# A change to a kernel

A Trainium2 kernel in raw Bass. Each change is traced through the code before it is run; then its result is given, and at the end why.

## The kernel

This version passes the check below. Parts that the changes do not touch are left out, as marked.

~~~python
from contextlib import ExitStack
import numpy as np
import concourse.bass as bass
from concourse import mybir
F32 = mybir.dt.float32
F32R = mybir.dt.float32r
ALU = mybir.AluOpType
ACT = mybir.ActivationFunctionType
AX_X = mybir.AxisListType.X
C = 64
PATCH = 16
SIDE = 14
TOK = SIDE * SIDE
CH = TOK // 2
G = 4
PAIR = 2 * TOK
IMG_ROW = 64
HALF_PX = PATCH // 2
QUADS = 8
HEADS = 8
EXPERTS = 8
EP = EXPERTS // 2
HCH = 2 * EXPERTS
LH, LR, LD = 8, 4, 32
# ... lines 25 to 28 left out
LN = {"a": 3, "m": 4, "3": 3, "4": 3, "5": 3, "6": 3}
# ... lines 30 to 35 stand in the diff
    if isinstance(value, int) and value <= 0:
        return
    eng.wait_ge(sem, value)
def wait_apart(eng, waits, sem, value):
    at_least(eng, sem, value)
    if not isinstance(value, int):
        eng.sem_inc(waits, 1)
class Links:
    def __init__(self, eng, sem, j, n):
        self.eng, self.sem, self.base, self.n, self.k = eng, sem, j * n, n, 0
    def mark(self, ins):
        self.k += 1
        ins.then_inc(self.sem, 1)
    def wait(self):
        self.eng.wait_ge(self.sem, self.base + self.k)
    def link(self, ins):
        self.mark(ins)
# ... lines 53 to 60 stand in the diff
    NP = B // 2
    with ExitStack() as ctx:
# ... lines 63 to 66 left out
        bank = [ctx.enter_context(nc.psum_tensor(f"bank{i}", [128, 512], F32)) for i in range(8)]
        v_dram = nc.dram_tensor("v_scratch", (NP, 2, C, TOK), F32, kind="Internal").ap()
        ctx_dram = nc.dram_tensor("ctx_scratch", (NP, 2, TOK, HEADS * C), F32, kind="Internal").ap()
        ident = sb("ident", [128, 128])
# ... lines 71 to 76 left out
        half = sb("half", [CH, G])
# ... lines 78 to 82 left out
        w1_hi = sb("w1_hi", [128, HCH, 128], F32R)
        w1_lo = sb("w1_lo", [128, HCH, 128], F32R)
        w2_t = sb("w2_t", [128, EP, 2, 128])
        wqk_hi, wqk_lo = sb("wqk_hi", [128, 64], F32R), sb("wqk_lo", [128, 64], F32R)
        wxa = sb("wxa", [128, 2, C + 1])
        wx_dup = sb("wx_dup", [128, 2, 2 * C])
        bdq, bdk = sb("bdq", [128, 2, 32]), sb("bdk", [128, 2, 32])
        bdv = sb("bdv", [128, 128])
        vt = sb("vt", [128, 2, C + 1])
        u_w = sb("u_w", [C + 1, LH, C])
        q_bias = sb("q_bias", [CH, 32])
        k_bias = sb("k_bias", [32, 1])
        m1_hi, m1_lo = sb("m1_hi", [128, 256], F32R), sb("m1_lo", [128, 256], F32R)
        f1_hi, f1_lo = sb("f1_hi", [128, 256], F32R), sb("f1_lo", [128, 256], F32R)
        m1_bias = sb("m1_bias", [128, 2])
        wr_hi, wr_lo = sb("wr_hi", [128, CH], F32R), sb("wr_lo", [128, CH], F32R)
        m2_w, f2_w = sb("m2_w", [128, 2, C]), sb("f2_w", [128, 2, C])
        tok_b = sb("tok_b", [128, 1])
        g1_dup, g2_dup = sb("g1_dup", [128, 1]), sb("g2_dup", [128, 1])
        g1_aug = sb("g1_aug", [C + 1, 1])
        ln1b, ln2b = sb("ln1b", [C, 1]), sb("ln2b", [C, 1])
        bx_c = sb("bx_c", [128, 2])
        mb1_c, fb1_c = sb("mb1_c", [128, 2]), sb("fb1_c", [128, 2])
# ... lines 106 to 108 left out
        bo_b, mb2_b, fb2_b = sb("bo_b", [CH, C]), sb("mb2_b", [CH, C]), sb("fb2_b", [CH, C])
        br_b = sb("br_b", [CH, 1])
        wk_dup = sb("wk_dup", [C, 128])
        wv_n, wg_n = sb("wv_n", [C, 2 * C]), sb("wg_n", [EXPERTS, 2 * C])
        wx_n = sb("wx_n", [C, 256])
        wo1_n = sb("wo1_n", [128, 2, C])
        q1_n, k1_n, v1_n = sb("q1_n", [128, LR]), sb("k1_n", [128, LR]), sb("v1_n", [128, LD])
        m1_n, f1_n = sb("m1_n", [128, 256]), sb("f1_n", [128, 256])
        wr_n = sb("wr_n", [128, 1])
        h = sb("h", [CH, NP, G, C])
        x_sb = sb("x_sb", [128, SIDE, SIDE * PATCH])
# ... lines 120 to 136 left out
        prob_t = [sb(f"prob_t{c}", [128, 2 * HEADS * CH]) for c in range(2)]
        ctx_sb = [sb(f"ctx_sb{c}", [CH, HEADS * C]) for c in range(2)]
# ... lines 139 to 146 stand in the diff
        gs = sb("gs", [CH, G, EXPERTS])
# ... lines 148 to 157 left out
        x_m, x_l1, x_l2, x_l3 = (x_parts[:, k * PAIR:(k + 1) * PAIR] for k in range(4))
        turned = prob_t[0][0:CH, 0:3 * G * 2 * C].rearrange("p (k g d c) -> p k g d c", k=3, g=G, d=2)
        y_m, y_2, x4 = (turned[:, k] for k in range(3))
        tie_w = prob_t[1][0:CH, 0:G * TOK].rearrange("p (g t) -> p g t", g=G)
        w_b = prob_t[1][0:CH, G * TOK:G * TOK + PAIR]
        base3 = prob_t[1][0:CH, G * TOK + PAIR:G * TOK + PAIR + G * C].rearrange("p (g c) -> p g c", g=G)
        fx, h4, o_t, o_sb = (ctx_sb[k // 2][:, :].rearrange("p (k g c) -> p k g c", k=2, g=G)[:, k % 2] for k in range(4))
        hid2, hid3 = (ctx_r[0][m][:, :, :].rearrange("p (k m) t -> p k (m t)", k=2) for m in range(2))
# ... lines 166 to 179 left out
        w_i = sb("w_i", [CH, G])
        rank_w = sb("rank_w", [CH, G])
        w_sel = sb("w_sel", [CH, G])
        S = {}
# ... lines 184 to 190 stand in the diff
             "v_written v_ld0 v_ld1 g_ready g_kept scores_ready max_ready exp_done pt_ready pt_dve pt_act "
             "pv_ready pv_kept back_ready ctx_norm ctx_wr0 ctx_wr1 ctx_ld00 ctx_ld01 ctx_ld10 ctx_ld11 wo_ready wo_sum wo_turned wo_added recip_done")
        sems("sp_waits pe_waits dve_waits")
        sems("xm_t xm_hi xm_split gate_ready gate_link gate_exp comb_ready comb_stored cb_ready cb_stored ff1_ready "
# ... lines 195 to 197 left out
        sems("l2_xt l2_hi l2_split l2_ff l2_gelu l2_out l2_h4 l2_base")
        sems("l3_xt l3_hi l3_split l3_w l3_wb l3_wi l3_wis l3_rank l3_ff l3_gelu l3_out l3_t l3_mul l3_fin l3_base "
             "l3_stored")
        v_ld = (S["v_ld0"], S["v_ld1"])
        x_ld = (S["x_ld0"], S["x_ld1"])
# ... lines 203 to 209 stand in the diff
        def g_cols(g):
            c, m = g // 2, g % 2
            return slice(m * TOK + c * CH, m * TOK + (c + 1) * CH)
# ... lines 213 to 217 left out
        def free_slot(eng, kind, j, k):
            s = slot_of(kind, j, k) - 2
            while s >= -len(SLOTS):
                n, what = s // len(SLOTS), SLOTS[s % len(SLOTS)]
                before = n + (what[0] == "g")
                if 0 <= before < NP:
                    if what[0] == "g":
                        eng.wait_ge(S["g_kept"], 4 * before + 2 * int(what[1]) + 2)
                    else:
# ... lines 227 to 249 stand in the diff
                L.append((f1_n[k * C:(k + 1) * C, :], a["L1_ffn_w1"]))
                L.append((wr_n[k * C:(k + 1) * C, :], a["L1_ffn_wr"]))
# ... lines 252 to 269 left out
            L.append((fb1_c[:, :], a["L1_ffn_b1"].rearrange("(k p) -> p k", k=2)))
            L.append((f2_w[:, :, :], a["L1_ffn_w2"].rearrange("(k p) o -> p k o", k=2)))
# ... lines 272 to 292 stand in the diff
                sp.dma_start(ctx_dram[j, m, c * CH:(c + 1) * CH, :], ctx_sb[c][:, :]).then_inc(ctx_wr[c], 16)
            def read_ctx(j, m):
                for c in range(2):
                    wait_apart(sp, S["sp_waits"], ctx_wr[c], 16 * (2 * j + m + 1))
                at_least(sp, S["wo_ready"], j - 1)
                src = ctx_dram[j, m].rearrange("s n -> (s n)").rearrange("(k p t) -> p k t", k=4, t=TOK)
# ... lines 299 to 302 left out
            def read_v(j, m):
                wait_apart(sp, S["sp_waits"], S["v_written"], 16 * (j + 1))
                wait_apart(sp, S["sp_waits"], S["pv_ready"], 4 * j - 2 + 2 * m)
                src = v_dram[j, m].rearrange("o s -> (o s)").rearrange("(k p d) -> p k d", k=2, d=C)
                sp.dma_start(v_tok[:, m, :, :], src).then_inc(v_ld[m], 16)
            def body1(i, live):
                def at(lag, step, *args):
                    if live(lag):
                        step(i - lag, *args)
                at(4, write_ctx, 3)
                at(3, write_ctx, 0)
                at(3, read_v, 1)
# ... lines 315 to 323 stand in the diff
            for j in range(0, NP):
                sp.wait_ge(S["l3_fin"], j + 1)
                for c in range(2):
                    dst = out.rearrange("(j m) (c p) d -> j c p m d", m=2, c=2)[j, c]
                    sp.dma_start(dst, o_sb[:, 2 * c:2 * c + 2, :]).then_inc(S["l3_stored"], 16)
            sp.wait_ge(S["l3_stored"], 32 * NP)
        @block.gpsimd
        def _(pool):
# ... lines 332 to 355 left out
            def norm_apply(j, n):
                tt = nc.gpsimd.tensor_tensor
                scale = rstd[n][:, :].unsqueeze(2).to_broadcast([CH, G, C])
                pool.wait_ge(S[f"pow_{n}"], POW[n] * j + 2)
                if n == "3":
                    at_least(pool, S["l1_x3b"], j)
                    at_least(pool, S["ln_4"], LN["4"] * j)
                    dst = x3
                else:
                    at_least(pool, S["ln_m"], LN["m"] * j)
                    dst = centred
                tt(dst[:, :, :], h[:, j], mv[n][:, :, 0:1].to_broadcast([CH, G, C]),
                   ALU.subtract).then_inc(S[f"pow_{n}"], 1)
                pool.wait_ge(S[f"pow_{n}"], POW[n] * j + 3)
                if n == "3":
                    tt(x3[:, :, :], x3[:, :, :], scale, ALU.mult).then_inc(S["ln_3"], 1)
# ... lines 372 to 377 stand in the diff
                pool.wait_ge(S["l3_base"], j + 1)
                at_least(pool, S["l3_stored"], 32 * j)
                nc.gpsimd.tensor_tensor(o_sb[:, :, :], o_t[:, :, :], base3[:, :, :], ALU.add).then_inc(S["l3_fin"], 1)
            pool.wait_ge(S["consts_ready"], 14)
            def spread_x(j, k):
                m, half = k // 2, k % 2
                pool.wait_ge(x_ld[m], 48 * (j + 1))
                if k == 0:
# ... lines 386 to 393 stand in the diff
                def at(lag, step, *args):
                    if live(lag):
                        step(i - lag, *args)
                at(1, rstd_pow, "a")
                at(0, spread_x, 0)
# ... lines 399 to 405 stand in the diff
                if ep > 1:
                    pool.wait_ge(S["prod_sum"], 3 * j + ep - 1)
                nc.gpsimd.tensor_tensor(prod[:, 0, :], prod[:, 0, :], prod[:, ep, :],
                                        ALU.add).then_inc(S["prod_sum"], 1)
# ... lines 410 to 434 left out
                def at(lag, step, *args):
                    if live(lag):
                        step(i - lag, *args)
# ... lines 438 to 454 left out
        def _(pe):
            pe.wait_ge(S["w_first"], 16 * N_FIRST)
            pe.wait_ge(S["consts_ready"], 14)
            def begin(name, *needs):
                at_least(pe, S["setup_done"], idx[name] - 7)
                for n in needs:
                    pe.wait_ge(S["setup_done"], idx[n] + 1)
            def done(ins):
                ins.then_inc(S["setup_mm"], 1)
            def mm(o, l, r, start=True, stop=True):
                return nc.tensor.matmul(o, l, r, start=start, stop=stop)
            def flat(t):
                return t[:, :, :, :].rearrange("p g k c -> p g (k c)")
# ... lines 468 to 481 left out
            begin("wo")
            for k in range(4):
# ... lines 484 to 544 stand in the diff
            def tok_part(j, q0, q1):
                if q0 == 0:
                    pe.wait_ge(S["x_spread"], 4 * (j + 1))
# ... lines 548 to 561 left out
            def turn_norm(y, o, ln, j, ready):
                pe.wait_ge(S[ln], LN[ln[3:]] * (j + 1))
                for g in range(G):
                    last = nc.tensor.transpose(o[:, g_cols(g)], y[:, g, 0:2 * C], ident[0:CH, 0:CH])
                last.then_inc(S[ready], 1)
# ... lines 567 to 641 left out
            def body1(i, live):
                def at(lag, step, *args):
                    if live(lag):
                        step(i - lag, *args)
# ... lines 646 to 687 left out
                at(2, weigh_v, 1)
# ... lines 689 to 695 stand in the diff
                    o = bank[4][0:CH, PAIR + g * EXPERTS:PAIR + (g + 1) * EXPERTS]
                    mm(o, x_m[:, g_cols(g)], wg_hi[:, :], start=True, stop=False)
# ... lines 698 to 704 left out
            def spread_gate(j, ep):
                if ep == 0:
                    pe.wait_ge(S["comb_stored"], j + 1)
                else:
                    pe.wait_ge(S["cb_stored"], EP * j + ep)
                mm(bank[4][:, 0:PAIR], pick_r[:, ep, :], comb_t[:, :]).then_inc(S["cb_ready"], 1)
            def ff1(j, u):
                for q in (2 * u, 2 * u + 1):
# ... lines 713 to 719 stand in the diff
                    at_least(pe, S["moe_added"], j)
                at_least(pe, S["prod_done"], EP * j + ep - 1)
# ... lines 722 to 778 left out
            def mlp_in(j, k, b, start, ready, gelu, hi, lo, x):
                if k == 0:
                    pe.wait_ge(S[start], j + 1)
                else:
                    pe.wait_ge(S[gelu], 2 * j + 1)
                mm2(bank[b][:, 0:PAIR], hi[:, k * 128:(k + 1) * 128], lo[:, k * 128:(k + 1) * 128],
                    x[:, :]).then_inc(S[ready], 1)
            def mlp_out(j, b, gelu, hid_t, w, ready):
                pe.wait_ge(S[gelu], 2 * j + 2)
                for g in range(G):
                    for k in range(2):
                        last = mm(bank[b][0:CH, g * C:(g + 1) * C], hid_t[:, k, g_cols(g)], w[:, k, :],
                                  start=(k == 0), stop=(k == 1))
# ... lines 792 to 802 stand in the diff
                turn_norm(flat(y_m), bank[4], "ln_m", j, "xm_t")
# ... lines 804 to 806 left out
            def turn_l2(j):
                at_least(pe, S["l2_h4"], j)
# ... lines 809 to 815 stand in the diff
            def l2_in(j, k):
                mlp_in(j, k, 6, "l2_split", "l2_ff", "l2_gelu", m1_hi, m1_lo, x_l2)
# ... lines 818 to 826 stand in the diff
                        step(i - lag, *args)
# ... lines 828 to 831 left out
# ... lines 832 to 837 stand in the diff
# ... lines 838 to 840 left out
# ... lines 841 to 849 stand in the diff
# ... lines 850 to 862 left out
# ... lines 863 to 877 stand in the diff
                nc.scalar.activation(dst[:, :], bank[b][:, 0:PAIR], ACT.Copy).then_inc(S[hi], 1)
# ... lines 879 to 916 left out
            def body1(i, live):
                def at(lag, step, *args):
                    if live(lag):
                        step(i - lag, *args)
                at(3, exps, 1, 2)
                at(3, exps, 1, 3)
                at(3, exps, 2, 0)
                at(3, store_probs, 1, 1)
                at(3, exps, 2, 1)
                at(2, store_xt)
                at(3, exps, 2, 2)
                at(3, exps, 2, 3)
                at(3, store_probs, 1, 3)
                at(2, store_g, 0)
                at(2, store_g, 1)
                at(3, store_probs, 2, 1)
                at(3, exps, 3, 0)
                at(3, exps, 3, 1)
                at(2, store_g, 2)
                at(2, store_g, 3)
                at(3, store_probs, 2, 3)
                at(3, store_probs, 3, 1)
                at(3, exps, 3, 2)
                at(3, exps, 3, 3)
                at(2, exps, 0, 0)
                at(2, exps, 0, 1)
                at(3, store_probs, 3, 3)
                at(5, store_h1)
                at(2, exps, 0, 2)
                at(2, store_probs, 0, 1)
                at(2, exps, 0, 3)
                at(2, exps, 1, 0)
# ... lines 949 to 961 stand in the diff
                at_least(act, S["cb_ready"], EP * j)
                nc.scalar.activation(comb_t[:, :], bank[4][0:C, 0:PAIR], ACT.Copy).then_inc(S["comb_stored"], 1)
            def store_gate(j, ep):
                act.wait_ge(S["cb_ready"], EP * j + ep + 1)
# ... lines 966 to 984 left out
# ... lines 985 to 991 stand in the diff
                if k == 0:
                    at_least(act, S[out_sem], j)
                nc.scalar.activation(hid_t[:, k, :], bank[b][:, 0:PAIR], func,
                                     bias=bias[:, k:k + 1]).then_inc(S[done], 1)
# ... lines 996 to 1002 stand in the diff
                hi_part(j, x_l1, 5, "l1_xt", "l1_hi", "l1_q", j)
# ... lines 1004 to 1010 stand in the diff
                        step(i - lag, *args)
# ... lines 1012 to 1033 left out
                at(0, relu, 5)
# ... lines 1035 to 1040 stand in the diff
                at(0, store_gate, 1)
# ... lines 1042 to 1047 left out
        def _(dve):
            V = nc.vector
# ... lines 1050 to 1056 stand in the diff
            zero.mark(V.memset(comb2[:], 0.0))
            zero.mark(V.memset(n3[:, :, 2 * C:2 * C + 1], 1.0))
            zero.mark(V.memset(g1_aug[C:C + 1, :], 1.0))
            zero.wait()
# ... lines 1061 to 1063 left out
            def start(name):
                dve.wait_ge(S["setup_mm"], idx[name] + 1)
            def finish(ins):
                ins.then_inc(S["setup_done"], 1)
            def split(hi, lo, src, scalar):
                zero.link(V.tensor_scalar(hi, src, scalar, None, ALU.mult))
                return V.scalar_tensor_tensor(out=lo, in0=src, scalar=scalar, in1=hi.bitcast(F32), op0=ALU.mult,
                                              op1=ALU.subtract)
# ... lines 1072 to 1097 left out
            for b in range(2):
# ... lines 1099 to 1142 stand in the diff
                    wait_apart(dve, S["dve_waits"], S[f"ln_{n}"], LN[n] * j)
# ... lines 1144 to 1161 left out
            def lo_part(j, dst, b, hi, split_sem):
                dve.wait_ge(S[hi], j + 1)
                tt(dst[C:128, :], bank[b][C:128, 0:PAIR], dst[C:128, :].bitcast(F32),
                   ALU.subtract).then_inc(S[split_sem], 1)
# ... lines 1166 to 1213 left out
            def body1(i, live):
                def at(lag, step, *args):
                    if live(lag):
                        step(i - lag, *args)
# ... lines 1218 to 1253 left out
                at(2, neg_max, 3, 0)
# ... lines 1255 to 1261 stand in the diff
                if ep == 0:
                    at_least(dve, S["moe_ready"], j)
                V.scalar_tensor_tensor(out=prod[:, ep, :], in0=bank[2 + ep % 2][:, 0:PAIR], scalar=b2_c[:, ep:ep + 1],
                                       in1=comb_b[:, ep, :], op0=ALU.add, op1=ALU.mult).then_inc(S["prod_done"], 1)
# ... lines 1266 to 1321 left out
            def store(j, dst, src, ready, done, free=None):
                dve.wait_ge(S[ready], j + 1)
                if free:
                    at_least(dve, S[free], j)
                V.tensor_copy(dst, src).then_inc(S[done], 1)
# ... lines 1327 to 1346 left out
            def tokens(b):
                return bank[b][0:CH, 0:256].rearrange("p (g c) -> p g c", g=G)
# ... lines 1349 to 1354 left out
            def store_qm(j):
                store(j, q_t[:, :, :], bank[5][0:C, 0:TOK].rearrange("p (c t) -> p c t", c=2), "l1_m", "l1_qts",
                      "l1_attn")
# ... lines 1358 to 1364 stand in the diff
                at_least(dve, S["l2_base"], 2 * j)
                at_least(dve, S["ln_5"], LN["5"] * j)
                tt(fx[:, :, :], tokens(5), x3b[:, :, :], ALU.add).then_inc(S["l1_fx"], 1)
            def add_h4(j):
# ... lines 1369 to 1371 left out
                tt(h4[:, :, :], tokens(6), base2[:, :, :], ALU.add).then_inc(S["l2_h4"], 1)
# ... lines 1373 to 1379 stand in the diff
                    ln_stats(n, j, lambda g: h[:, j, g, :], "wo_added", j + 1)
# ... lines 1381 to 1398 left out
            def lo_l1(j):
                lo_part(j, x_l1, 5, "l1_hi", "l1_split")
# ... lines 1401 to 1407 stand in the diff
                        step(i - lag, *args)
# ... lines 1409 to 1412 left out
                at(2, weigh, 2)
# ... lines 1414 to 1425 stand in the diff
                at(3, store_m)
# ... lines 1427 to 1437 left out
                at(4, norm_apply, "6")
# ... lines 1439 to 1445 stand in the diff
        "L1_attn_ln2_b", "L1_attn_W1", "L1_attn_b1", "L1_attn_W2", "L1_attn_b2", "L1_ffn_attention_mask", "L1_ffn_wr",
# ... lines 1447 to 1466 left out
~~~

## The check

Each version is built for the chip and then run in the instruction-level simulator with its race detector on. The run must end, and the outputs must be finite and agree with the reference within bounds. A version can fail by a data race, a semaphore race, a deadlock, NaN or inf, wrong values, a read of memory that it has not written, or a refusal by the build. The simulator fills memory that was never written with NaN and refuses most reads of bytes that still belong to an earlier tile. The race detector takes semaphore waits and drains, with what follows from them, as order. Queue order serves between TensorE's matmuls and transposes, except in the row-tile case below; on another engine it does not order a compute instruction's write after an earlier compute instruction's read, whatever the distance. It also counts as data races, when nothing orders them, two engines on one PSUM bank and 32-partition quadrant, reads included; two matmuls from different row tiles of one tiling mode into one bank and quadrant; and two Pool instructions in which different Q7 cores both read or both write the same 16 partitions, the cores being counted from each operand's start partition. A wait on an engine's compute instruction covers its earlier compute instructions. Most reads of SBUF or PSUM bytes last written under another tensor's name are refused, padding included.

## Change 1, to the kernel above

~~~diff
--- before.py
+++ after.py
@@ -30,6 +30,7 @@
 POW = {n: 3 if n in POOL_NORMS else 2 for n in LN}
 DEPTH1 = 5
 WO_AFTER = 3
+FF1_BANK = (1, 7)
 KEPT = 5
 DEPTH = 5
 def at_least(eng, sem, value):
@@ -53,8 +54,8 @@
         self.wait()
     def end(self):
         assert self.k == self.n, (self.k, self.n)
-def run_lagged(eng, pairs, depth, body):
-    for i in range(pairs + depth):
+def run_lagged(eng, pairs, depth, body, first=0, end=None):
+    for i in range(first, pairs + depth if end is None else end):
         body(i, lambda lag, i=i: 0 <= i - lag < pairs)
 def vit_tower(nc, a, out):
     B = a["x"].shape[0]
@@ -139,8 +140,10 @@
         ctx_r = [[sb(f"ctx_r{b}{m}", [128, 4, TOK]) for m in range(2)] for b in range(2)]
         hid = sb("hid", [128, 2, 4, PAIR])
         x_px = hid[:, :, :, :].rearrange("p a b t -> p (a b t)").rearrange("p (m q t) -> p m q t", m=2, q=HALF_PX)
-        w1_n = hid[:, :, :, :].rearrange("p a b t -> p (a b t)")[:, 0:HCH * 2 * C].rearrange("p (q c) -> p q c", q=HCH)
-        w2_n = prob_t[1][:, 0:EP * 256].rearrange("p (q n) -> p q n", q=EP)
+        spare = [ctx_r[k // 2][k % 2][:, :, :].rearrange("p k t -> p (k t)") for k in range(4)]
+        w1_in = [spare[k][:, 0:n * 128].rearrange("p (q c) -> p q c", q=n) for k, n in enumerate((6, 6, 4))]
+        w2_in = (spare[3][:, 0:3 * 256].rearrange("p (q n) -> p q n", q=3),
+                 spare[2][:, 512:512 + 256].rearrange("p (q n) -> p q n", q=1))
         wtok_n = prob[0][0:C, 0:3 * PATCH * PATCH]
         wq_n = prob[1][0:C, 0:2 * HEADS * C].rearrange("p (n c) -> p n c", n=HEADS)
         wo_n = prob_t[0][0:C, 0:512]
@@ -184,7 +187,7 @@
         def sems(names):
             for n in names.split():
                 S[n] = sem(n)
-        sems("w_first w_loaded consts_ready zeroed setup_mm setup_done setup_link")
+        sems("w_first w_ffn w_loaded consts_ready zeroed setup_mm setup_done setup_link")
         for n in NORMS:
             sems(f"ln_{n} pow_{n}")
         sems("x_ld0 x_ld1 x_spread tok_ready tok_stored h0_ready xt_ready xt_stored v_ready v_stored "
@@ -203,7 +206,7 @@
         ctx_wr, ctx_ld = (S["ctx_wr0"], S["ctx_wr1"]), ((S["ctx_ld00"], S["ctx_ld01"]), (S["ctx_ld10"], S["ctx_ld11"]))
         GATE_LINKS, KLINKS, QLINKS = 12, 3, 6
         SETUP = ["tok0", "tok1", "a0", "a1", "wv", "wo", "wg", "w1_0", "w1_1", "w1_2", "w1_3", "w2_0", "w2_1",
-                 "wx", "bfull", "wqk", "qb", "kb", "vt", "u0", "u1", "u2", "u3", "b1m"]
+                 "wx", "bfull", "wqk", "qb", "kb", "vt", "u"]
         idx = {n: k for k, n in enumerate(SETUP)}
         def sbank(name):
             return bank[idx[name] % 8]
@@ -227,23 +230,33 @@
                         eng.wait_ge(S["exp_done"], 16 * before + 2 * int(what[1]) + 2)
                     return
                 s -= 2
-        N_FIRST = 13
-        def weight_loads():
-            col = lambda v: v.rearrange("(p a) -> p a", a=1)
-            L = []
-            L.append((wtok_n, a["L0_tok_W"]))
+        def col(v):
+            return v.rearrange("(p a) -> p a", a=1)
+        def first_loads():
+            L = [(wtok_n, a["L0_tok_W"])]
             for k in range(2):
                 w = slice(k * C, (k + 1) * C)
                 L.append((wq_n[:, :, w], a["L0_attn_Wq"].rearrange("(n o) c -> o n c", n=HEADS)))
+                L.append((wk_dup[:, k * C:(k + 1) * C], a["L0_attn_Wk"]))
                 L.append((wv_n[:, w], a["L0_attn_Wv"]))
+                L.append((tok_b[k * C:(k + 1) * C, :], col(a["L0_tok_b"])))
+            L.append((wo_n, a["L0_attn_Wo"]))
+            return L
+        def expert_loads():
+            L = []
+            for k in range(2):
+                w = slice(k * C, (k + 1) * C)
+                w1 = a["L0_ffn_W1"].rearrange("e (k p) c -> p (e k) c", k=2)
+                for n in range(3):
+                    L.append((w1_in[n][:, :, w], w1[:, 6 * n:min(6 * n + 6, HCH)]))
                 L.append((wg_n[:, w], a["L0_ffn_Wg"]))
-                L.append((w1_n[:, :, w], a["L0_ffn_W1"].rearrange("e (k p) c -> p (e k) c", k=2)))
-                L.append((wk_dup[:, k * C:(k + 1) * C], a["L0_attn_Wk"]))
-            L.append((wo_n, a["L0_attn_Wo"]))
-            L.append((w2_n, a["L0_ffn_W2"].rearrange("(q r) d n -> (r d) q n", r=2)))
-            assert len(L) == N_FIRST
+            w2 = a["L0_ffn_W2"].rearrange("(q r) d n -> (r d) q n", r=2)
+            L.append((w2_in[0], w2[:, 0:3]))
+            L.append((w2_in[1], w2[:, 3:4]))
+            return L
+        def late_loads():
+            L = []
             for k in range(2):
-                L.append((tok_b[k * C:(k + 1) * C, :], col(a["L0_tok_b"])))
                 L.append((g1_dup[k * C:(k + 1) * C, :], col(a["L1_attn_ln1_g"])))
                 L.append((g2_dup[k * C:(k + 1) * C, :], col(a["L1_attn_ln2_g"])))
                 L.append((m1_n[k * C:(k + 1) * C, :], a["L1_attn_W1"]))
@@ -272,21 +285,26 @@
             L.append((fb2_b[:, :], a["L1_ffn_b2"].partition_broadcast(CH)))
             L.append((br_b[:, :], a["L1_ffn_br"].partition_broadcast(CH)))
             return L
-        N_LOADS = len(weight_loads())
+        N_FIRST, N_FFN, N_LATE = len(first_loads()), len(expert_loads()), len(late_loads())
+        def load_x(eng, j, m):
+            for ch in range(3):
+                p = IMG_ROW * m + PATCH * ch
+                src = a["x"].rearrange("(j m) c (r q) w -> j m c q r w", m=2, q=PATCH)[j, m, ch]
+                eng.dma_start(x_sb[p:p + PATCH, :, :], src).then_inc(x_ld[m], 16)
+        def load_weights(eng, k):
+            for n, loads in (("w_first", first_loads()), ("w_ffn", expert_loads()), ("w_loaded", late_loads())):
+                for dst, src in loads[k::2]:
+                    eng.dma_start(dst, src).then_inc(S[n], 16)
         block = ctx.enter_context(nc.Block())
         @block.sync
         def _(sp):
+            load_x(sp, 0, 0)
             with nc.allow_non_contiguous_dma(reason="bias vectors, a few kB in all"):
-                for k, (dst, src) in enumerate(weight_loads()):
-                    if k % 2 == 0:
-                        sp.dma_start(dst, src).then_inc(S["w_first" if k < N_FIRST else "w_loaded"], 16)
-            sp.wait_ge(S["zeroed"], 2)
-            def load_x(j, m):
-                at_least(sp, S["x_spread"], 4 * j - 2 + 2 * m if j else 0)
-                for ch in range(3):
-                    p = IMG_ROW * m + PATCH * ch
-                    src = a["x"].rearrange("(j m) c (r q) w -> j m c q r w", m=2, q=PATCH)[j, m, ch]
-                    sp.dma_start(x_sb[p:p + PATCH, :, :], src).then_inc(x_ld[m], 16)
+                load_weights(sp, 0)
+            def next_x(j, m):
+                if j > 0:
+                    sp.wait_ge(S["x_spread"], 4 * j - 2 + 2 * m)
+                    load_x(sp, j, m)
             def write_ctx(j, u):
                 m, c = u // 2, u % 2
                 wait_apart(sp, S["sp_waits"], S["ctx_norm"], 4 * j + u + 1)
@@ -315,9 +333,9 @@
                 at(2, write_v)
                 at(2, read_v, 0)
                 at(4, read_ctx, 1)
-                at(0, load_x, 0)
+                at(0, next_x, 0)
                 at(3, write_ctx, 1)
-                at(0, load_x, 1)
+                at(0, next_x, 1)
                 at(3, read_ctx, 0)
                 at(3, write_ctx, 2)
             run_lagged(sp, NP, DEPTH1, body1)
@@ -372,6 +390,8 @@
                 else:
                     at_least(pool, S["xm_t"], j)
                     for k in range(2):
+                        if j == 0 and k == 0:
+                            pool.wait_ge(S["pv_ready"], 4 * NP - 1)
                         tt(y_m[:, :, k, :], centred[:, :, :], scale, ALU.mult).then_inc(S["ln_m"], 1)
             def finish_pair(j):
                 pool.wait_ge(S["l3_mul"], j + 1)
@@ -386,8 +406,8 @@
                     at_least(pool, S["tok_ready"], j)
                     at_least(pool, S["ln_a"], LN["a"] * j)
                 at_least(pool, S["x_spread"], 4 * j + k)
-                src = x_sb[IMG_ROW * m:IMG_ROW * (m + 1), :, :].rearrange("p r (c q) -> p r c q", q=PATCH)
-                dst = x_px[IMG_ROW * half:IMG_ROW * (half + 1), m, :, :].rearrange("p q (r c) -> p r c q", r=SIDE)
+                src = x_sb[IMG_ROW * m:IMG_ROW * m + 48, :, :].rearrange("p r (c q) -> p r c q", q=PATCH)
+                dst = x_px[IMG_ROW * half:IMG_ROW * half + 48, m, :, :].rearrange("p q (r c) -> p r c q", r=SIDE)
                 nc.gpsimd.tensor_copy(dst, src[:, :, :, HALF_PX * half:HALF_PX * (half + 1)])\
                     .then_inc(S["x_spread"], 1)
             def body1(i, live):
@@ -399,7 +419,7 @@
                 at(0, spread_x, 1)
                 at(0, spread_x, 2)
                 at(0, spread_x, 3)
-            pool.wait_ge(S["setup_done"], idx["w1_3"] + 1)
+            pool.wait_ge(S["zeroed"], 2)
             run_lagged(pool, NP, DEPTH1, body1)
             def sum_experts(j, ep):
                 pool.wait_ge(S["prod_done"], EP * j + ep + 1)
@@ -484,61 +504,23 @@
                 last = nc.tensor.transpose(sbank("wo")[:, k * C:(k + 1) * C], wo_n[:, k * 128:(k + 1) * 128],
                                            ident[0:C, 0:C])
             done(last)
+            pe.wait_ge(S["w_ffn"], 16 * N_FFN)
             begin("wg")
             done(nc.tensor.transpose(sbank("wg")[:, 0:EXPERTS], wg_n[:, :], ident[0:EXPERTS, 0:EXPERTS]))
             for b in range(4):
                 begin(f"w1_{b}")
                 for k in range(4):
                     last = nc.tensor.transpose(sbank(f"w1_{b}")[:, k * 128:(k + 1) * 128],
-                                               w1_n[:, 4 * b + k, :], ident[:, :])
+                                               w1_in[(4 * b + k) // 6][:, (4 * b + k) % 6, :], ident[:, :])
                 done(last)
             for b in range(2):
                 begin(f"w2_{b}")
                 for k in range(4):
                     ep, hc = 2 * b + k // 2, k % 2
                     last = nc.tensor.transpose(sbank(f"w2_{b}")[:, k * 128:(k + 1) * 128],
-                                               w2_n[:, ep, hc * 128:(hc + 1) * 128], ident[:, :])
+                                               w2_in[ep // 3][:, ep % 3, hc * 128:(hc + 1) * 128], ident[:, :])
                 done(last)
-            pe.wait_ge(S["w_loaded"], 16 * (N_LOADS - N_FIRST))
-            begin("wx")
-            for k in range(2):
-                last = nc.tensor.transpose(sbank("wx")[:, k * C:(k + 1) * C], wx_n[:, k * 128:(k + 1) * 128],
-                                           ident[0:C, 0:C])
-            done(last)
-            begin("bfull")
-            for k in range(2):
-                last = mm(sbank("bfull")[:, k:k + 1], wx_n[:, k * 128:(k + 1) * 128], ln1b[:, :])
-            done(last)
-            begin("wqk", "wx", "bfull")
-            for t, bd in enumerate((bdq, bdk)):
-                for k in range(2):
-                    last = mm(sbank("wqk")[:, t * 32:(t + 1) * 32], wx_dup[:, k, :], bd[:, k, :],
-                              start=(k == 0), stop=(k == 1))
-            done(last)
-            begin("qb")
-            for k in range(2):
-                last = mm(sbank("qb")[0:CH, 0:32], wxa[:, k, C:C + 1].to_broadcast([128, CH]), bdq[:, k, :],
-                          start=(k == 0), stop=(k == 1))
-            done(last)
-            begin("kb")
-            for k in range(2):
-                last = mm(sbank("kb")[0:32, 0:1], bdk[:, k, :], wxa[:, k, C:C + 1], start=(k == 0), stop=(k == 1))
-            done(last)
-            begin("vt")
-            for k in range(2):
-                last = mm(sbank("vt")[:, k * (C + 1):(k + 1) * (C + 1)], bdv[:, :], wxa[:, k, :])
-            done(last)
-            for i in range(4):
-                begin(f"u{i}", "vt")
-                r = slice(LD * i, LD * (i + 1))
-                for k in range(2):
-                    last = mm(sbank(f"u{i}")[0:C + 1, k * C:(k + 1) * C], vt[r, k, :], wo1_n[r, k, :])
-                done(last)
-            begin("b1m")
-            for k in range(2):
-                last = mm(sbank("b1m")[:, k:k + 1], m1_n[0:C, k * 128:(k + 1) * 128], ln2b[:, :])
-            done(last)
-            pe.wait_ge(S["setup_done"], len(SETUP) + 1)
+            pe.wait_ge(S["setup_done"], idx["w2_1"] + 1)
             def mm2(o, hi, lo, x):
                 mm(o, hi, x, start=True, stop=False)
                 return mm(o, lo, x, start=False, stop=True)
@@ -689,7 +671,46 @@
                 at(2, turn_probs, 2, 2)
                 at(2, turn_probs, 2, 3)
                 at(1, g_mm, 1)
-            run_lagged(pe, NP, DEPTH1, body1)
+            run_lagged(pe, NP, DEPTH1, body1, 0, NP + DEPTH1 - 2)
+            def first_of(*needs):
+                for n in needs:
+                    pe.wait_ge(S["setup_done"], idx[n] + 1)
+            def setup_wx():
+                pe.wait_ge(S["w_loaded"], 16 * N_LATE)
+                for k in range(2):
+                    last = nc.tensor.transpose(bank[5][:, k * C:(k + 1) * C], wx_n[:, k * 128:(k + 1) * 128],
+                                               ident[0:C, 0:C])
+                done(last)
+                for k in range(2):
+                    mm(bank[6][:, k:k + 1], wx_n[:, k * 128:(k + 1) * 128], ln1b[:, :])
+                for k in range(2):
+                    last = mm(bank[6][:, 2 + k:3 + k], m1_n[0:C, k * 128:(k + 1) * 128], ln2b[:, :])
+                done(last)
+            def setup_qkv():
+                first_of("wx", "bfull")
+                for t, bd in enumerate((bdq, bdk)):
+                    for k in range(2):
+                        last = mm(bank[5][:, t * 32:(t + 1) * 32], wx_dup[:, k, :], bd[:, k, :],
+                                  start=(k == 0), stop=(k == 1))
+                done(last)
+                for k in range(2):
+                    last = mm(bank[6][0:CH, 0:32], wxa[:, k, C:C + 1].to_broadcast([128, CH]), bdq[:, k, :],
+                              start=(k == 0), stop=(k == 1))
+                done(last)
+                for k in range(2):
+                    last = mm(bank[2][0:32, 0:1], bdk[:, k, :], wxa[:, k, C:C + 1], start=(k == 0), stop=(k == 1))
+                done(last)
+                for k in range(2):
+                    last = mm(bank[3][:, k * (C + 1):(k + 1) * (C + 1)], bdv[:, :], wxa[:, k, :])
+                done(last)
+            U_BANK = (5, 6, 2, 3)
+            def setup_u():
+                first_of("wqk", "qb", "kb", "vt")
+                for i in range(4):
+                    r = slice(LD * i, LD * (i + 1))
+                    for k in range(2):
+                        last = mm(bank[U_BANK[i]][0:C + 1, k * C:(k + 1) * C], vt[r, k, :], wo1_n[r, k, :])
+                done(last)
             def gate_mm(j):
                 pe.wait_ge(S["xm_split"], j + 1)
                 for g in range(G):
@@ -713,7 +734,7 @@
                     if q == 0:
                         pe.wait_ge(S["xm_split"], j + 1)
                     at_least(pe, S["relu_done"], HCH * j + q - 1)
-                    mm2(bank[q % 2][:, 0:PAIR], w1_hi[:, q, :], w1_lo[:, q, :], x_m[:, :]).then_inc(S["ff1_ready"], 1)
+                    mm2(bank[FF1_BANK[q % 2]][:, 0:PAIR], w1_hi[:, q, :], w1_lo[:, q, :], x_m[:, :]).then_inc(S["ff1_ready"], 1)
             def ff2(j, ep):
                 pe.wait_ge(S["relu_done"], HCH * j + 4 * ep + 4)
                 if ep == 0:
@@ -792,11 +813,11 @@
                 last.then_inc(S[ready], 1)
             def l3_w(j):
                 pe.wait_ge(S["l3_split"], j + 1)
-                mm2(bank[7][0:CH, 0:PAIR], wr_hi[:, :], wr_lo[:, :], x_l3[:, :]).then_inc(S["l3_w"], 1)
+                mm2(bank[0][0:CH, 0:PAIR], wr_hi[:, :], wr_lo[:, :], x_l3[:, :]).then_inc(S["l3_w"], 1)
             def l3_wi(j):
                 wait_apart(pe, S["pe_waits"], S["l3_wb"], j + 1)
                 for g in range(G):
-                    last = nc.tensor.transpose(bank[7][0:CH, 400 + g:401 + g], w_b[0:1, g_cols(g)], ident[0:1, 0:1])
+                    last = nc.tensor.transpose(bank[0][0:CH, 400 + g:401 + g], w_b[0:1, g_cols(g)], ident[0:1, 0:1])
                 last.then_inc(S["l3_wi"], 1)
             def turn_xm(j):
                 at_least(pe, S["cb_stored"], EP * j)
@@ -809,7 +830,7 @@
                 turn_norm(flat(y_2), bank[6], "ln_5", j, "l2_xt")
             def turn_l3(j):
                 at_least(pe, S["l3_t"], j)
-                turn_norm(flat(x4), bank[7], "ln_6", j, "l3_xt")
+                turn_norm(flat(x4), bank[0], "ln_6", j, "l3_xt")
             def l1_qm(j):
                 l1_qt(j)
                 l1_m(j)
@@ -818,9 +839,9 @@
             def l2_out(j):
                 mlp_out(j, 6, "l2_gelu", hid2, m2_w, "l2_out")
             def l3_in(j, k):
-                mlp_in(j, k, 7, "l3_wis", "l3_ff", "l3_gelu", f1_hi, f1_lo, x_l3)
+                mlp_in(j, k, 0, "l3_wis", "l3_ff", "l3_gelu", f1_hi, f1_lo, x_l3)
             def l3_out(j):
-                mlp_out(j, 7, "l3_gelu", hid3, f2_w, "l3_out")
+                mlp_out(j, 0, "l3_gelu", hid3, f2_w, "l3_out")
             def body2(i, live):
                 def at(lag, step, *args):
                     if live(lag):
@@ -832,6 +853,8 @@
                 at(5, l3_w)
                 at(4, l2_in, 1)
                 at(1, ff1, 0)
+                if i == 1:
+                    setup_wx()
                 at(3, l1_g)
                 at(2, moe_out)
                 at(5, l3_wi)
@@ -841,9 +864,16 @@
                 at(1, ff1, 2)
                 at(5, l3_in, 0)
                 at(1, turn_gate)
+                if i == 1:
+                    setup_qkv()
                 at(3, l1_mt)
                 at(1, ff1, 3)
+                if i == 1:
+                    setup_u()
+                    body1(NP + DEPTH1 - 1, lambda lag: lag == DEPTH1)
                 at(1, spread_gate, 0)
+                if i == 1:
+                    first_of("u")
                 at(3, l1_attn)
                 at(1, ff2, 0)
                 at(1, ff1, 4)
@@ -863,15 +893,21 @@
                 at(1, ff1, 7)
                 at(0, turn_xm)
                 at(4, turn_l3)
+            pe.wait_ge(S["exp_done"], 16 * NP)
+            run_lagged(pe, NP, DEPTH, body2, 0, 1)
+            run_lagged(pe, NP, DEPTH1, body1, NP + DEPTH1 - 2, NP + DEPTH1 - 1)
+            pe.wait_ge(S["pt_dve"], 8 * NP)
+            pe.wait_ge(S["pt_act"], 8 * NP)
+            pe.wait_ge(S["ctx_norm"], 4 * NP)
+            run_lagged(pe, NP, DEPTH, body2, 1, 2)
             pe.wait_ge(S["wo_added"], NP)
-            run_lagged(pe, NP, DEPTH, body2)
+            run_lagged(pe, NP, DEPTH, body2, 2, NP + DEPTH)
         @block.scalar
         def _(act):
+            load_x(act, 0, 1)
             with nc.allow_non_contiguous_dma(reason="bias vectors, a few kB in all"):
-                for k, (dst, src) in enumerate(weight_loads()):
-                    if k % 2 == 1:
-                        act.dma_start(dst, src).then_inc(S["w_first" if k < N_FIRST else "w_loaded"], 16)
-            act.wait_ge(S["w_loaded"], 16 * (N_LOADS - N_FIRST))
+                load_weights(act, 1)
+            act.wait_ge(S["w_first"], 16 * N_FIRST)
             def hi_part(j, dst, b, ready, hi, free, free_at):
                 act.wait_ge(S[ready], j + 1)
                 at_least(act, S[free], free_at)
@@ -949,13 +985,14 @@
                 at(1, store_tok)
                 at(2, exps, 1, 1)
                 at(2, store_probs, 0, 3)
-            run_lagged(act, NP, DEPTH1, body1)
+            run_lagged(act, NP, DEPTH1, body1, 0, NP + DEPTH1 - 1)
+            act.wait_ge(S["w_loaded"], 16 * N_LATE)
             def relu(j, q):
                 ep = q // 4
                 act.wait_ge(S["ff1_ready"], HCH * j + q + 1)
                 if q % 4 == 0:
                     at_least(act, S["ff2_ready"], EP * j + ep - 1)
-                nc.scalar.activation(hid[:, ep % 2, q % 4, :], bank[q % 2][:, 0:PAIR], ACT.Relu,
+                nc.scalar.activation(hid[:, ep % 2, q % 4, :], bank[FF1_BANK[q % 2]][:, 0:PAIR], ACT.Relu,
                                      bias=b1_c[:, q:q + 1]).then_inc(S["relu_done"], 1)
             def store_comb(j):
                 act.wait_ge(S["comb_ready"], j + 1)
@@ -985,7 +1022,7 @@
             def router_bias(j):
                 act.wait_ge(S["l3_w"], j + 1)
                 at_least(act, S["l3_rank"], 5 * j)
-                nc.scalar.activation(w_b[:, :], bank[7][0:CH, 0:PAIR], ACT.Identity,
+                nc.scalar.activation(w_b[:, :], bank[0][0:CH, 0:PAIR], ACT.Identity,
                                      bias=br_b[:, :]).then_inc(S["l3_wb"], 1)
             def gelu(j, k, b, ff, done, hid_t, bias, func, out_sem):
                 act.wait_ge(S[ff], 2 * j + k + 1)
@@ -996,7 +1033,7 @@
             def l2_gelu(j, k):
                 gelu(j, k, 6, "l2_ff", "l2_gelu", hid2, m1_bias, ACT.Gelu, "l2_out")
             def l3_gelu(j, k):
-                gelu(j, k, 7, "l3_ff", "l3_gelu", hid3, fb1_c, ACT.Gelu_apprx_tanh, "l3_out")
+                gelu(j, k, 0, "l3_ff", "l3_gelu", hid3, fb1_c, ACT.Gelu_apprx_tanh, "l3_out")
             def hi_xm(j):
                 hi_part(j, x_m, 4, "xm_t", "xm_hi", "ff1_ready", HCH * j)
             def hi_l1(j):
@@ -1004,7 +1041,7 @@
             def hi_l2(j):
                 hi_part(j, x_l2, 6, "l2_xt", "l2_hi", "l2_ff", 2 * j)
             def hi_l3(j):
-                hi_part(j, x_l3, 7, "l3_xt", "l3_hi", "l3_ff", 2 * j)
+                hi_part(j, x_l3, 0, "l3_xt", "l3_hi", "l3_ff", 2 * j)
             def body2(i, live):
                 def at(lag, step, *args):
                     if live(lag):
@@ -1035,6 +1072,8 @@
                 at(0, store_comb)
                 at(0, relu, 6)
                 at(0, relu, 7)
+                if i == 0:
+                    body1(NP + DEPTH1 - 1, lambda lag: lag == DEPTH1)
                 at(0, store_gate, 0)
                 at(4, l3_gelu, 0)
                 at(0, relu, 8)
@@ -1050,7 +1089,7 @@
             def tt(o, x, y, op):
                 return V.tensor_tensor(o, x, y, op)
             for m in range(2):
-                V.memset(x_sb[IMG_ROW * m + 32:IMG_ROW * (m + 1), :, :], 0.0).then_inc(S["zeroed"], 1)
+                V.memset(hid[IMG_ROW * m + 32:IMG_ROW * (m + 1), :, :, :], 0.0).then_inc(S["zeroed"], 1)
             zero = Links(dve, S["setup_link"], 0, 0)
             for t in (w_tok[:], bdq[:], bdk[:], bdv[:], m_bd[:]):
                 zero.mark(V.memset(t, 0.0))
@@ -1099,44 +1138,47 @@
                 start(f"w2_{b}")
                 finish(V.tensor_copy(w2_t[:, 2 * b:2 * b + 2, :, :].rearrange("p q k n -> p (q k n)"),
                                      sbank(f"w2_{b}")[:, :]))
-            dve.wait_ge(S["w_loaded"], 16 * (N_LOADS - N_FIRST))
-            for i in range(4):
-                r = slice(LD * i, LD * (i + 1))
-                for k in range(2):
-                    n = 4 * k + i
-                    zero.mark(V.tensor_copy(bdq[r, k, n * LR:(n + 1) * LR], q1_n[r, :]))
-                    zero.mark(V.tensor_copy(bdk[r, k, n * LR:(n + 1) * LR], k1_n[r, :]))
-                zero.mark(V.tensor_copy(bdv[r, r], v1_n[r, :]))
-            zero.wait()
-            start("wx")
-            wx_t = sbank("wx")[:, 0:2 * C].rearrange("p (k c) -> p k c", k=2)
-            zero.mark(V.tensor_copy(wx_dup[:, :, 0:C], wx_t))
-            zero.mark(V.tensor_copy(wx_dup[:, :, C:2 * C], wx_t))
-            finish(V.tensor_copy(wxa[:, :, 0:C], wx_t))
-            start("bfull")
-            finish(tt(wxa[:, :, C], sbank("bfull")[:, 0:2], bx_c[:, :], ALU.add))
-            start("wqk")
-            finish(split(wqk_hi[:, :], wqk_lo[:, :], sbank("wqk")[:, 0:64], g1_dup[:, 0:1]))
-            start("qb")
-            finish(V.tensor_copy(q_bias[:, :], sbank("qb")[0:CH, 0:32]))
-            start("kb")
-            finish(V.tensor_copy(k_bias[:, :], sbank("kb")[0:32, 0:1]))
-            start("vt")
-            finish(V.tensor_copy(vt[:, :, :], sbank("vt")[:, 0:2 * (C + 1)].rearrange("p (k c) -> p k c", k=2)))
-            for i in range(4):
-                start(f"u{i}")
-                finish(V.tensor_scalar(u_w[:, i::4, :],
-                                       sbank(f"u{i}")[0:C + 1, 0:2 * C].rearrange("p (k o) -> p k o", k=2),
-                                       g1_aug[:, 0:1], None, ALU.mult))
-            start("b1m")
-            zero.mark(tt(m1_bias[:, :], sbank("b1m")[:, 0:2], mb1_c[:, :], ALU.add))
-            split_m = split(m1_hi[:, :], m1_lo[:, :], m1_n[:, :], g2_dup[:, 0:1])
-            zero.mark(split_m)
-            zero.mark(split(f1_hi[:, :], f1_lo[:, :], f1_n[:, :], 1.0))
-            zero.link(V.tensor_copy(wr_hi[:, :], wr_n[:, 0:1].to_broadcast([128, CH])))
-            finish(tt(wr_lo[:, :], wr_n[:, 0:1].to_broadcast([128, CH]), wr_hi[:, :].bitcast(F32), ALU.subtract))
-            zero.wait()
-            V.engine_nop().then_inc(S["setup_done"], 1)
+            def setup_bd():
+                dve.wait_ge(S["w_loaded"], 16 * N_LATE)
+                for i in range(4):
+                    r = slice(LD * i, LD * (i + 1))
+                    for k in range(2):
+                        n = 4 * k + i
+                        zero.mark(V.tensor_copy(bdq[r, k, n * LR:(n + 1) * LR], q1_n[r, :]))
+                        zero.mark(V.tensor_copy(bdk[r, k, n * LR:(n + 1) * LR], k1_n[r, :]))
+                    zero.mark(V.tensor_copy(bdv[r, r], v1_n[r, :]))
+                zero.mark(split(m1_hi[:, :], m1_lo[:, :], m1_n[:, :], g2_dup[:, 0:1]))
+                zero.mark(split(f1_hi[:, :], f1_lo[:, :], f1_n[:, :], 1.0))
+                zero.link(V.tensor_copy(wr_hi[:, :], wr_n[:, 0:1].to_broadcast([128, CH])))
+                zero.mark(tt(wr_lo[:, :], wr_n[:, 0:1].to_broadcast([128, CH]), wr_hi[:, :].bitcast(F32), ALU.subtract))
+                zero.wait()
+            def setup_wx():
+                start("wx")
+                wx_t = bank[5][:, 0:2 * C].rearrange("p (k c) -> p k c", k=2)
+                zero.mark(V.tensor_copy(wx_dup[:, :, 0:C], wx_t))
+                zero.mark(V.tensor_copy(wx_dup[:, :, C:2 * C], wx_t))
+                finish(V.tensor_copy(wxa[:, :, 0:C], wx_t))
+                start("bfull")
+                zero.mark(tt(m1_bias[:, :], bank[6][:, 2:4], mb1_c[:, :], ALU.add))
+                finish(tt(wxa[:, :, C], bank[6][:, 0:2], bx_c[:, :], ALU.add))
+            def setup_qkv():
+                start("wqk")
+                finish(split(wqk_hi[:, :], wqk_lo[:, :], bank[5][:, 0:64], g1_dup[:, 0:1]))
+                start("qb")
+                finish(V.tensor_copy(q_bias[:, :], bank[6][0:CH, 0:32]))
+                start("kb")
+                finish(V.tensor_copy(k_bias[:, :], bank[2][0:32, 0:1]))
+                start("vt")
+                finish(V.tensor_copy(vt[:, :, :], bank[3][:, 0:2 * (C + 1)].rearrange("p (k c) -> p k c", k=2)))
+            def setup_u():
+                start("u")
+                for i in range(4):
+                    last = V.tensor_scalar(u_w[:, i::4, :],
+                                           bank[(5, 6, 2, 3)[i]][0:C + 1, 0:2 * C].rearrange("p (k o) -> p k o", k=2),
+                                           g1_aug[:, 0:1], None, ALU.mult)
+                    if i < 3:
+                        zero.mark(last)
+                finish(last)
             def ln_stats(n, j, src, ready, ready_at):
                 wait_apart(dve, S["dve_waits"], S[ready], ready_at)
                 if n in POOL_NORMS:
@@ -1255,7 +1297,8 @@
                 at(2, neg_max, 3, 1)
                 at(2, store_probs, 2, 0)
                 at(2, store_pv, 1)
-            run_lagged(dve, NP, DEPTH1, body1)
+            run_lagged(dve, NP, DEPTH1, body1, 0, NP + DEPTH1 - 2)
+            setup_bd()
             def weigh(j, ep):
                 dve.wait_ge(S["ff2_ready"], EP * j + ep + 1)
                 dve.wait_ge(S["cb_stored"], EP * j + ep + 1)
@@ -1358,7 +1401,7 @@
                 store(j, m_t[:, :, :, :].rearrange("p m n r -> p n m r"),
                       bank[5][0:C, 320:384].rearrange("p (n m r) -> p n m r", n=LH, m=2), "l1_m", "l1_ms", "l1_mt")
             def store_w_i(j):
-                store(j, w_i[:, :], bank[7][0:CH, 400:404], "l3_wi", "l3_wis")
+                store(j, w_i[:, :], bank[0][0:CH, 400:404], "l3_wi", "l3_wis")
             def add_fx(j):
                 dve.wait_ge(S["l1_attn"], j + 1)
                 dve.wait_ge(S["l1_x3b"], j + 1)
@@ -1373,7 +1416,7 @@
             def add_b2(j):
                 dve.wait_ge(S["l3_out"], j + 1)
                 at_least(dve, S["l3_fin"], j)
-                tt(o_t[:, :, :], tokens(7), fb2_b[:, :].unsqueeze(1).to_broadcast([CH, G, C]),
+                tt(o_t[:, :, :], tokens(0), fb2_b[:, :].unsqueeze(1).to_broadcast([CH, G, C]),
                    ALU.add).then_inc(S["l3_t"], 1)
             def norm_stats(j, n):
                 if n == "m":
@@ -1401,7 +1444,7 @@
             def lo_l2(j):
                 lo_part(j, x_l2, 6, "l2_hi", "l2_split")
             def lo_l3(j):
-                lo_part(j, x_l3, 7, "l3_hi", "l3_split")
+                lo_part(j, x_l3, 0, "l3_hi", "l3_split")
             def body2(i, live):
                 def at(lag, step, *args):
                     if live(lag):
@@ -1414,12 +1457,18 @@
                 at(3, store_k_t)
                 at(2, weigh, 3)
                 at(1, gate_scores)
+                if i == 1:
+                    setup_wx()
                 at(0, norm_stats, "m")
                 at(3, store_kx)
                 at(2, add_experts)
                 at(5, store_w_i)
                 at(2, norm_stats, "3")
                 at(1, gate_weights)
+                if i == 1:
+                    setup_qkv()
+                    setup_u()
+                    body1(NP + DEPTH1 - 1, lambda lag: lag == DEPTH1)
                 at(4, add_h4)
                 at(3, store_qm)
                 at(4, norm_stats, "6")
@@ -1439,7 +1488,9 @@
                 at(2, q_shift)
                 at(5, add_b2)
                 at(3, lo_l2)
-            run_lagged(dve, NP, DEPTH, body2)
+            run_lagged(dve, NP, DEPTH, body2, 0, 1)
+            run_lagged(dve, NP, DEPTH1, body1, NP + DEPTH1 - 2, NP + DEPTH1 - 1)
+            run_lagged(dve, NP, DEPTH, body2, 1, NP + DEPTH)
 _INS = ["x", "L0_tok_W", "L0_tok_b", "L0_attn_Wq", "L0_attn_Wk", "L0_attn_Wv", "L0_attn_Wo", "L0_ffn_Wg", "L0_ffn_bg",
         "L0_ffn_W1", "L0_ffn_b1", "L0_ffn_W2", "L0_ffn_b2", "L1_attn_ln1_g", "L1_attn_ln1_b", "L1_attn_Wx",
         "L1_attn_bx", "L1_attn_Wq", "L1_attn_Wk", "L1_attn_Wv", "L1_attn_Wo", "L1_attn_bo", "L1_attn_ln2_g",
~~~

### Trace

1. Hunks in order.
- `FF1_BANK = (1, 7)`; `run_lagged` gains `first` and `end`.
- The staging views of W1 and W2 move from `hid` and `prob_t[1]` to the four `ctx_r` tensors.
- New semaphore `w_ffn`. `SETUP` shrinks: `u0`..`u3` become `u`, and `b1m` goes.
- The loads split into first, expert and late lists. `load_x` serves SP and ACT, and later pairs use `next_x`.
- Pool `y_m` waits on `pv_ready`. `spread_x` copies 48 partitions. Pool starts after `zeroed`.
- PE attention setup moves into `body2` i == 1, in banks 5, 6, 2, 3. ff1 takes banks 1 and 7, and l3 takes bank 0.
- ACT waits `w_first` before `body1` and `w_loaded` before `body2`. DVE zeroes `hid`, and its setup is moved.
- The tails of `body1` interleave with `body2` on PE, ACT and DVE.

2. `ctx_r` staging. Each tensor has 4*196 = 784 columns. W1 takes 768, 768 and 512; W2 takes 768 in the fourth and 512:768 in the third. Nothing overlaps. For q = 15, q // 6 = 2 and q % 6 = 3, inside the 4 slots. For ep = 3 the index is `w2_in[1]`, slot 0. Both views belong to the same tensor names. Can `read_ctx(0, ·)` overwrite them early? It waits `ctx_wr`, which follows `ctx_norm`, which follows PE work issued after `pe.wait_ge(S["setup_done"], idx["w2_1"] + 1)`. That line closes it.

3. Load counts. First: 1 + 2*4 + 1 = 10. Experts: 2*(3 + 1) + 2 = 10. The `[k::2]` slices on two queues cover each list once. All waits are for full totals, so no partial count can satisfy them; the Trainium skill warns that only the full count proves that DMA data landed. `tok_b` is now in the first list, which ACT awaits. `b1_c` and similar constants follow `w_loaded`, awaited by ACT before `body2`, by DVE in `setup_bd` and by PE in `setup_wx`.

4. Image loads. Pair 0 has m = 0 on SP and m = 1 on ACT, three DMAs each, so each `x_ld` reaches 48 and Pool waits `48 * (j + 1)`. For j = 1, m = 1, SP waits `x_spread` >= 4, when both readers of that half are done and the first 48 has been seen. No semaphore race here.

5. Padding. `x_sb` rows 48..63 and 112..127 are never written. Is any read? The source is `IMG_ROW * m + 48`, so none is. In `hid`, DVE zeroes partitions 32..63 and 96..127 over all columns, and Pool fills 0..47 and 64..111. All 128 partitions are written, with zeros in the padding. Pool waits `zeroed` >= 2 before overwriting 32..47, so the overlap is ordered. `x_px` has 2*8*196 = 3136 columns, exactly the size of `hid`. The later `relu` writes `hid` only after PE work that follows `tok_part`.

6. Setup numbers. idx: w2_1 12, wx 13, bfull 14, wqk 15, qb 16, kb 17, vt 18, u 19. PE raises `setup_mm` by 2, 4 and 1 from 13 to 20, and DVE's `finish` calls match: 2, 4, 1. `first_of("wx", "bfull")` waits 15, which covers the earlier `wx_dup`, `m1_bias` and `bdq` writes on DVE. `vt` waits 19 and `u` waits 20.

7. Setup banks. wqk overwrites bank 5 and qb overwrites bank 6 after setup_done 15, so the reads of wx and bfull are over. `setup_u` writes 5, 6, 2, 3 after 19. Its four row tiles go to four different banks, so no row-tile conflict arises. ff2 writes 2 and 3 only after `first_of("u")`. Each column that `setup_wx` computes in bank 6 is a lone start=True matmul; by the Trainium skill's PSUM page, clearing bits leaves data in place, so earlier columns survive.

8. DVE `Links`. `zero.k` continues through `setup_bd`, `setup_wx` and `setup_qkv`. Every link waits for the total of all previous marks, all raised by DVE. Is `q_bias` read later on DVE without order? PE waits setup_done 20 at i = 1, and DVE later waits on PE results, which closes it.

9. Tails of `body1`. At i = NP+2 the lag 3 work of pair NP-1 is issued. At NP+3 lags 4 and 5 remain, at NP+4 only lag 5. PE: up to NP+2, `body2(0)`, NP+3, `body2(1)` with NP+4 inside. DVE: the same order. ACT: up to NP+3, then `body2(0)` with NP+4 inside. ACT's `relu` 0 to 10 have lag 0 where PE's `ff1` has lag 1, so for these ACT i = 0 pairs with PE i = 1. Every iteration is issued exactly once.

10. Is there a cycle at PE i = 1? PE issues `setup_wx` before `turn_gate`; DVE runs `setup_wx` before `gate_weights`, so `turn_gate` is fed. PE `setup_qkv` needs only DVE's `setup_wx`. `ff1` 3 feeds ACT `relu` 6 and 7, placed before ACT's tail. PE `setup_u` needs DVE's `setup_qkv`, which follows `gate_weights`. All three then reach the tail of pair NP-1, before `spread_gate` and `store_gate`. No cycle in the printed order.

11. DVE's `norm_stats(1, "m")` waits `wo_added` >= 2 before the tail that adds pair NP-1. With NP = 2 that would block. The batch is not printed; with NP >= 3 the value is reached earlier. A second unseen place is the lag of DVE's low part for `x_m`: in `body2(0)` it would wait for ACT's `xm_hi`, queued behind ACT's NP+3 tail. The line is left out. PE's `gate_mm`, which needs `xm_split`, is a later step, so lag 1 on DVE would be free.

12. `y_m` over `prob_t[0]`. Can Pool overwrite transposed probabilities still in use? Units go 4 per pair with c = u % 2, and the last unit with c = 0 is u = 2, giving `pv_ready` 4*NP - 1, exactly the new wait. PE issues `weigh_v` 1 at lag 2, and the exps of unit 3 finish at ACT lag 3. Unit 2 thus appears to fall at PE lag 3, before PE blocks on `ln_m` in `turn_xm(0)`. The exact line is left out.

13. Phase-one banks. PE waits `exp_done` 16*NP before bank 4 is written, then `pt_dve`, `pt_act` and `ctx_norm` totals before banks 1, 7, 5, 6, 2, 3. The remaining wo work must use a bank outside these; moving ff1 off bank 0 while l3 (first at i = 4) takes it fits that. Its bank line is left out.

14. The printed lines show no fault. The riskiest access is Pool's first `y_m` write over `prob_t[0]`, closed by `pool.wait_ge(S["pv_ready"], 4 * NP - 1)`. The remaining risk is a deadlock or bank conflict in the unseen tail lines. The forecast is a pass.

Verdict before the run: it passes the check (chance of passing: 71 in 100).

### Result

The version passed the check. It also gave the right result on a Trainium2 chip.

## Why change 1 passed

A near version failed with a data race:

~~~text
PsumBankConflict: PSUM bank conflict (core 0): PE WRITE(bank5) and the earlier PE WRITE(bank5) both use PSUM bank 5, partitions 0-31, and nothing orders them: the earlier instruction is PE instruction #5415 and engine PE is only synchronized with PE instructions through #5410. PSUM collision: two Tensor Engine matmuls from different row tiles (stationary operands at SBUF partitions 0 and 32, tiling mode 32x128) write the same PSUM bank quadrant (partitions 0-64 and 0-64) without ordering. The PE array runs different row tiles of one tiling mode concurrently; on trn2 this is NRT error 1004 (PSUM_COLLISION) at 4 or more fp32 columns per matmul and silently wrong sums at 1-2 columns.
[cut]
~~~

From that version to this one (the hunks that bear on the fault; 4 others are left out):

~~~diff
--- before.py
+++ after.py
@@ -702,4 +704,5 @@
                     last = mm(bank[3][:, k * (C + 1):(k + 1) * (C + 1)], bdv[:, :], wxa[:, k, :])
                 done(last)
+            U_BANK = (5, 6, 2, 3)
             def setup_u():
                 first_of("wqk", "qb", "kb", "vt")
@@ -707,8 +710,5 @@
                     r = slice(LD * i, LD * (i + 1))
                     for k in range(2):
-                        last = mm(bank[5][0:C + 1, (2 * i + k) * C:(2 * i + k + 1) * C], vt[r, k, :], wo1_n[r, k, :])
-                done(last)
-                for k in range(2):
-                    last = mm(bank[6][:, k:k + 1], m1_n[0:C, k * 128:(k + 1) * 128], ln2b[:, :])
+                        last = mm(bank[U_BANK[i]][0:C + 1, k * C:(k + 1) * C], vt[r, k, :], wo1_n[r, k, :])
                 done(last)
             def gate_mm(j):
@@ -870,8 +870,9 @@
                 at(1, ff1, 3)
                 if i == 1:
+                    setup_u()
                     body1(NP + DEPTH1 - 1, lambda lag: lag == DEPTH1)
                 at(1, spread_gate, 0)
                 if i == 1:
-                    setup_u()
+                    first_of("u")
                 at(3, l1_attn)
                 at(1, ff2, 0)
@@ -1174,11 +1175,9 @@
                 for i in range(4):
                     last = V.tensor_scalar(u_w[:, i::4, :],
-                                           bank[5][0:C + 1, 2 * i * C:2 * (i + 1) * C].rearrange("p (k o) -> p k o", k=2),
+                                           bank[(5, 6, 2, 3)[i]][0:C + 1, 0:2 * C].rearrange("p (k o) -> p k o", k=2),
                                            g1_aug[:, 0:1], None, ALU.mult)
                     if i < 3:
                         zero.mark(last)
                 finish(last)
-                start("b1m")
-                finish(tt(m1_bias[:, :], bank[6][:, 0:2], mb1_c[:, :], ALU.add))
             def ln_stats(n, j, src, ready, ready_at):
                 wait_apart(dve, S["dve_waits"], S[ready], ready_at)
@@ -1469,6 +1468,6 @@
                 if i == 1:
                     setup_qkv()
+                    setup_u()
                     body1(NP + DEPTH1 - 1, lambda lag: lag == DEPTH1)
-                    setup_u()
                 at(4, add_h4)
                 at(3, store_qm)
~~~

The easiest place to break is `setup_u`. `r = slice(LD * i, LD * (i + 1))` takes both operands from partitions 0, 32, 64 and 96, so each `i` is a different row tile, with no wait between them. Queue order does not cover row tiles. The rule is in the message, the stated check and the Trainium skill's PSUM page: two row tiles of one tiling mode may not write one bank and quadrant unordered.

`U_BANK = (5, 6, 2, 3)` keeps it right with one bank per `i`. The two `k` matmuls that share a bank come from the same row tile. DVE reads through the matching `bank[(5, 6, 2, 3)[i]]`.

The near version put all eight products in `bank[5][0:C + 1, (2 * i + k) * C:(2 * i + k + 1) * C]`. Its columns were disjoint, but the message names bank 5, operands at partitions 0 and 32, and outputs on partitions 0-64. That fits `i` = 0 against `i` = 1; the exact `k` is not named.

Using banks 2 and 3 brings in `ff2`, whose results are read from `bank[2 + ep % 2]`. `setup_u()` now comes earlier, and `first_of("u")` makes PE wait for DVE's reads before `at(1, ff2, 0)`.

The trace in hindsight. The forecast was right. Step 7 decided it: "Its four row tiles go to four different banks", together with `first_of("u")` before `ff2`. Step 14 named the `y_m` write over `prob_t[0]` as riskiest, whereas the near version broke at the writes of step 7. Step 11 (the place where `wo_added` is raised, and the low part's lag), step 12 (the unit's lag on PE) and step 13 (the bank of the remaining wo work) rested on left-out lines. The pass settles these for the batch that was run: no block at `norm_stats(1, "m")`, no race on `prob_t[0]`, no bank conflict in the tail. A batch giving NP = 2 is not shown, so step 11's block there remains unconfirmed.

To carry over. When small matmuls whose operands start at partitions 0, 32, 64 and 96 are packed together, check that no two row tiles of one tiling mode write one PSUM bank and quadrant unordered, for example by giving each row tile its own bank as here, since disjoint columns and TensorE queue order do not separate them. Then check that the extra banks are drained before their next user writes.
